# A change to a kernel

A Trainium2 kernel in raw Bass. Each change is traced through the code before it is run; then its result is given, and at the end why.

## The inputs

From the reference program:

~~~python
kernel_name = 'mk_prb_d1_jaxref_r8_9901a1'
~~~

The reference program's inputs, by name, type and shape:

~~~text
L0_attn_x: float32 [2, 512, 256]
L0_attn_Wq: float32 [256, 256]
L0_attn_Wk: float32 [256, 64]
L0_attn_Wv: float32 [256, 64]
L0_attn_Wo: float32 [256, 256]
L0_ffn_SU_ug: float32 [256]
L0_ffn_SU_dp: float32 [1024]
L0_ffn_Wscale_ug: float32 [2048]
L0_ffn_Wscale_dp: float32 [256]
L0_ffn_W_up: float32 [1024, 256]
L0_ffn_W_gate: float32 [1024, 256]
L0_ffn_W_down: float32 [256, 1024]
~~~

## The kernel

This version passes the check below. Parts that the changes do not touch are left out, as marked.

~~~python
from contextlib import ExitStack
import concourse.bass as bass
from concourse import mybir
ALU = mybir.AluOpType
ACT = mybir.ActivationFunctionType
AX = mybir.AxisListType
F32 = mybir.dt.float32
F32R = mybir.dt.float32r
BF16 = mybir.dt.bfloat16
P = 128
B, S, E = 2, 512, 256
TOK = B * S
NH, NKV = 16, 4
D = E // NH
R = NH // NKV
F = 1024
KE = E // P
KF = F // P
C = S // P
T = TOK // P
NG = B * NKV
EPS = 1e-5
SCALE = float(D) ** -0.5
MASKED = -1.0e30
Q_PART = (0, 0, 0, 1, 1, 2)
K_PART = (0, 1, 2, 0, 1, 0)
TERMS = len(Q_PART)
MAX_ROW = TERMS * D
STACK = MAX_ROW + 2
PV_ORDER = (0, 1, 3, 2)
TILES = [(b, what) for b in range(B) for what in ("kv", "q0", "q1", "f0", "f1")]
TILE_BANK = (4, 5, 6, 7, 1, 0, 2, 3, 1, 0)
STACKED = [i for i, (b, what) in enumerate(TILES) if what[0] != "f"]
TURN_BANK = ((0, 1), (2, 3))
V_BANK = (0, 2)
HAD_BANK = (2, 3, 6, 7)
OPENING = [("T", 0), ("H", 0), (0,), (1,), ("V", 0), ("T", 1), (2,), (3,), (4,), (5,), (6,), ("F", 0),
           ("F", 1), (7,), (8,), ("F", 2), (9,), ("V", 1), ("F", 3)]
AHEAD = sum(step[0] == "F" for step in OPENING)
S_UNITS = [(3, (0, 1)), (3, (2, 3)), (0, (0, 1, 2, 3)), (1, (0, 1, 2, 3)), (2, (0, 1)), (2, (2, 3))]
NS = len(S_UNITS)
MT_UNIT = 2
NT = 5
FFN = [(b, n) for b in range(B) for n in range(KF)]
EARLY = 2
H_RING = 3
SLOTS = (NG - EARLY) * NT
PAUSE = 3 * KF
GU_RING = 4
def ffn_bank(u):
    return 4 + 2 * (u % 2)
def t_bank(i):
    return 4 + 2 * (i % 2)
def split_after(slot):
    n, r = divmod(slot + 4, 3)
    return n if r == 0 and n >= 0 else None
LAST_SPLIT = max(split_after(slot) or 0 for slot in range(SLOTS))
POOL_SPLITS = 2
def block_kernel(nc, x, xT, wqkv, wgu, wd, wo, vec, cst, yT, parts_dram):
    with ExitStack() as ctx:
        def sb(name, shape, dt, c=ctx):
            return c.enter_context(nc.sbuf_tensor(name, shape, dt))
        def sem(name):
            return ctx.enter_context(nc.semaphore(name))
        q_stack = sb("q_stack", [P, B * NH, S], BF16)
        k_stack = sb("k_stack", [P, NG, S], BF16)
        v_ones = sb("v_ones", [P, B, C, NKV, 32], F32)
        cst_sb = sb("cst_sb", [P, 3, P], F32)
        ident = cst_sb[:, 0, :]
# ... lines 70 to 82 left out
        mv = sb("mv", [P, T, 2], F32)
        var_eps = sb("var_eps", [P, T], F32)
        rstd = sb("rstd", [P, T], F32)
        rowmax = sb("rowmax", [P, NG, C, R], F32)
        negmax = sb("negmax", [P, NG, C, 2, R], BF16)
        negmaxT = sb("negmaxT", [2 * R, 2, S], BF16)
        recip = sb("recip", [P, C, R], F32)
        wd_b = sb("wd_b", [P, KF, E], F32)
        h_sb = [sb("h_b0", [P, KF, S], F32), None]
        with ExitStack() as c:
            xh = sb("xh", [P, KE, TOK // 2], F32R, c)
            xl = sb("xl", [P, KE, TOK // 2], F32R, c)
            xh1 = sb("xh1", [P, KE, TOK // 2], F32R, c)
            xl1 = sb("xl1", [P, KE, TOK // 2], F32R, c)
        xh, xl = [xh, xh1], [xl, xl1]
        h_sb[1] = sb("h_b1", [P, KF, S], F32)
# ... lines 99 to 104 left out
        with ExitStack() as c:
# ... lines 106 to 114 left out
            fh = sb("fh", [P, KE, TOK], F32R, c)
            fl = sb("fl", [P, KE, TOK], F32R, c)
            silu = sb("silu", [P, 2, S], F32, c)
            up = sb("up", [P, 2, S], F32, c)
        probs = sb("probs", [P, 2, NT, 2 * S], F32)
        acc = sb("acc", [P, KE, TOK], F32)
        o_sb = sb("o_sb", [P, T, E], F32)
        with ExitStack() as c:
            oT_sb = sb("oT_sb", [P, 2, S], F32, c)
        out_sb = sb("out_sb", [P, 2, S], F32)
        h_hi = sb("h_hi", [P, H_RING, S], F32R)
        h_lo = sb("h_lo", [P, H_RING, S], F32R)
        oh = sb("oh", [P, KE, TOK], F32R)
        ol = sb("ol", [P, KE, TOK], F32R)
        wo_sb = sb("wo_sb", [P, KE, E], F32)
        wo_h = sb("wo_h", [P, KE, E], F32R)
        wo_l = sb("wo_l", [P, KE, E], F32R)
        bank = ctx.enter_context(nc.psum_tensor("bank", [P, 8, S], F32))
# ... lines 133 to 139 left out
        st_y = [sem(f"st_y{i}") for i in range(B * KE)]
# ... lines 141 to 161 left out
        negmaxT_done = sem("negmaxT_done")
# ... lines 163 to 167 left out
        w2_hi, w2_lo = sem("w2_hi"), sem("w2_lo")
        h_hi_done, h_lo_done = sem("h_hi_done"), sem("h_lo_done")
        h_used = sem("h_used")
        t_done = sem("t_done")
        exp_done = sem("exp_done")
        probs_masked = sem("probs_masked")
        pv_done = sem("pv_done")
        oT_out = sem("oT_out")
        o_turned = sem("o_turned")
        recip_done, o_done = sem("recip_done"), sem("o_done")
        acc_done = sem("acc_done")
        wo_hi, wo_lo = sem("wo_hi"), sem("wo_lo")
        ot_done = sem("ot_done")
        oh_done, ol_done = sem("oh_done"), sem("ol_done")
        attn_done = sem("attn_done")
        y_done = sem("y_done")
        block = ctx.enter_context(nc.Block())
        def toks(b):
            return slice(b * S, (b + 1) * S)
        @block.sync
        def _(sp):
            x_t = x.rearrange("(t p) e -> p t e", p=P)
            for i in range(2):
                sp.dma_start(x_sb[:, 2 * i:2 * i + 2, :], x_t[:, 2 * i:2 * i + 2, :]).then_inc(ld_x[i], 16)
            sp.dma_start(wd_b[:, :, :], wd.rearrange("(k p) n -> p k n", p=P)).then_inc(ld_wd, 16)
            sp.dma_start(wqkv_sb[:, :, :], wqkv.rearrange("(k p) n -> p k n", p=P)).then_inc(ld_wqkv, 16)
            for i in range(2, 4):
                sp.dma_start(x_sb[:, 2 * i:2 * i + 2, :], x_t[:, 2 * i:2 * i + 2, :]).then_inc(ld_x[i], 16)
            wgu_t = wgu.rearrange("(k p) n -> p k n", p=P)
            def load_gate_up(n):
                if n >= GU_RING:
                    sp.wait_ge(wgu_hi, n - GU_RING + 1)
                    sp.wait_ge(wgu_lo, n - GU_RING + 1)
                sp.dma_start(wgu_sb[:, n % GU_RING, :, :],
                             wgu_t[:, :, n * 2 * P:(n + 1) * 2 * P]).then_inc(ld_wgu[n % GU_RING], 16)
            for n in range(GU_RING):
                load_gate_up(n)
            def store_stack(j):
                b, what = TILES[STACKED[j]]
                sp.wait_ge(tile_first, STACKED[j] + 1)
                sp.wait_ge(part_m, j + 1)
                sp.wait_ge(part_l, j + 1)
                rows = slice(0, 64 if what == "kv" else P)
                sp.dma_start(parts_dram[j, rows], part[rows, j, :, :]).then_inc(st_parts[j], 16)
            def load_stack(j):
                b, what = TILES[STACKED[j]]
                sp.wait_ge(st_parts[j], 16)
                rows = slice(0, 64 if what == "kv" else P)
                src = parts_dram[j, rows].rearrange("(h d) a t -> a d h t", d=D)
                for blk in range(TERMS):
# ... lines 218 to 220 left out
                    else:
                        h0 = b * NH + int(what[1]) * NH // 2
                        dst = q_stack[blk * D:(blk + 1) * D, h0:h0 + NH // 2, :]
                        a = Q_PART[blk]
                    sp.dma_start(dst, src[a]).then_inc(ld_stack[j], 16)
            store_stack(0)
            store_stack(1)
# ... lines 228 to 240 left out
            for g in range(NG):
                sp.wait_ge(negmaxT_done, g + 1)
                for p in range(2):
                    sp.dma_start(q_stack[MAX_ROW + p:MAX_ROW + p + 1, g * R:(g + 1) * R, :],
                                 negmaxT[p * R:(p + 1) * R, g % 2, :]).then_inc(st_max[g], 16)
                if g == NG - EARLY - 1:
                    sp.wait_ge(h_done, len(FFN))
                    sp.dma_start(wo_sb[:, :, :], wo.rearrange("(k p) n -> p k n", p=P)).then_inc(ld_wo, 16)
                    sp.dma_start(acc[:, :, :], xT.rearrange("(k p) n -> p k n", p=P)).then_inc(ld_xT, 16)
            for i in range(B * KE):
                sp.wait_ge(y_done, i + 1)
                b, m = divmod(i, KE)
                sp.dma_start(yT[m * P:(m + 1) * P, toks(b)], out_sb[:, i % 2, :]).then_inc(st_y[i], 16)
            for i in range(B * KE):
                sp.wait_ge(st_y[i], 16)
        @block.gpsimd
        def _(pool):
            pool.memset(half[:, :], -0.5).then_inc(filled, 1)
            pool.wait_ge(filled, 1)
            pool.memset(v_ones[:, :, :, :, :], 1.0).then_inc(filled, 1)
            pool.wait_ge(filled, 2)
            for i in range(T // 2):
                pool.wait_ge(stat_done, 3 * (i + 1))
                pool.tensor_tensor(rstd[:, 2 * i:2 * i + 2], var_eps[:, 2 * i:2 * i + 2], half[:, :],
                                   ALU.pow).then_inc(rstd_done, 1)
                if i == 1:
                    pool.wait_ge(wqkv_hi, 1)
                    pool.wait_ge(ld_wqkv, 16)
                    pool.tensor_tensor(wqkv_l[:, :, :], wqkv_sb[:, :, :], wqkv_h[:, :, :].bitcast(F32),
                                       ALU.subtract).then_inc(wqkv_lo, 1)
            def gate_up_lo(n):
                pool.wait_ge(wgu_hi, n + 1)
                pool.wait_ge(ld_wgu[n % GU_RING], 16 * (n // GU_RING + 1))
                cols = slice(n * 2 * P, (n + 1) * 2 * P)
                pool.tensor_tensor(wgu_l[:, :, cols], wgu_sb[:, n % GU_RING, :, :],
                                   wgu_h[:, :, cols].bitcast(F32), ALU.subtract).then_inc(wgu_lo, 1)
            def hadamard_stage(s):
                src, dst = (wd_b, wd_a) if s % 2 else (wd_a, wd_b)
                if s:
                    pool.wait_ge(stage_done, 2 * s)
                else:
                    pool.wait_ge(had_out, 4)
                a = src[:, :, :].rearrange("p (u two w) n -> p two u (w n)", two=2, w=1 << s)
                o = dst[:, :, :].rearrange("p (u two w) n -> p two u (w n)", two=2, w=1 << s)
                pool.tensor_tensor(o[:, 0], a[:, 0], a[:, 1], ALU.add).then_inc(stage_done, 1)
                pool.tensor_tensor(o[:, 1], a[:, 0], a[:, 1], ALU.subtract).then_inc(stage_done, 1)
            for n in range(5):
                gate_up_lo(n)
# ... lines 289 to 292 left out
            gate_up_lo(7)
            pool.wait_ge(wgu_lo, KF)
            pool.memset(k_stack[MAX_ROW:MAX_ROW + 2, :, :], 1.0).then_inc(filled, 1)
            pool.wait_ge(filled, 3)
            hadamard_stage(2)
            pool.wait_ge(w2_hi, 1)
            pool.tensor_tensor(w2_l[:, :, :], wd_b[:, :, :], w2_h[:, :, :].bitcast(F32),
                               ALU.subtract).then_inc(w2_lo, 1)
            for u in range(KF, len(FFN)):
                b, n = FFN[u]
                pool.wait_ge(h_done, KF)
                pool.wait_ge(silu_done, u + 1)
                pool.wait_ge(up_out, u - KF + 1)
                pool.tensor_tensor(h_sb[b][:, n, :], up[:, u % 2, :], silu[:, u % 2, :],
                                   ALU.mult).then_inc(h_done, 1)
            def split_h(i):
                pool.wait_ge(h_hi_done, i + 1)
                pool.tensor_tensor(h_lo[:, i, :], h_sb[0][:, i, :], h_hi[:, i, :].bitcast(F32),
                                   ALU.subtract).then_inc(h_lo_done, 1)
            for i in range(NG * NT):
                g, k = divmod(i, NT)
                pool.wait_ge(exp_done, i + 1)
                u = probs[:, g % 2, k, :]
                if k < 2:
                    v, pattern = u.rearrange("p (h q) -> p h q", h=2)[:, :, 0:P], [[0, 2], [1, P]]
# ... lines 318 to 320 left out
                else:
                    v, pattern = u.rearrange("p (h q) -> p h q", h=4)[:, :, 0:P], [[0, 4], [1, P]]
                pool.affine_select(out=v, in_=v, pattern=pattern, compare_op=ALU.is_ge, fill=0.0, base=0,
                                   channel_multiplier=-1).then_inc(probs_masked, 1)
                n = split_after(i - EARLY * NT)
                if n in range(POOL_SPLITS):
                    split_h(n)
        @block.scalar
        def _(act):
            act.dma_start(cst_sb[:, :, :], cst.rearrange("(c p) n -> p c n", p=P)).then_inc(ld_cst, 16)
            act.dma_start(vec_sb[:, :], vec).then_inc(ld_vec, 16)
            act.wait_ge(filled, 1)
            act.activation(table_warm[:, :], half[:, 0:1], ACT.Silu)
            act.wait_ge(ld_cst, 16)
            act.copy(ident_bf[:, :], ident).then_inc(consts_cast, 1)
            act.copy(mask_bf[:, :], cst_sb[:, 2, :]).then_inc(consts_cast, 1)
            def gate_up_hi(n):
                act.wait_ge(ld_wgu[n % GU_RING], 16 * (n // GU_RING + 1))
                act.copy(wgu_h[:, :, n * 2 * P:(n + 1) * 2 * P],
                         wgu_sb[:, n % GU_RING, :, :]).then_inc(wgu_hi, 1)
            def x_hi(b, k):
                act.wait_ge(xT_done, KE * b + k + 1)
                act.copy(xh[b][:, k, :], bank[:, TURN_BANK[b][k], :]).then_inc(xh_done, 1)
            def tile_hi(i):
                b, what = TILES[i]
                act.wait_ge(tile_done, i + 1)
                ps = bank[:, TILE_BANK[i], :]
                if what[0] == "f":
                    act.copy(fh[:, int(what[1]), toks(b)], ps).then_inc(tile_first, 1)
                    return
                j = STACKED.index(i)
                if what == "kv":
                    act.copy(vT[64:P, b, :], ps[64:P, :]).then_inc(vT_done, 1)
                    act.copy(part[0:64, j, 0, :], ps[0:64, :]).then_inc(tile_first, 1)
                else:
                    act.copy(part[:, j, 0, :], ps).then_inc(tile_first, 1)
            def mid_part(i):
                if TILES[i][1][0] == "f":
                    return
                j = STACKED.index(i)
                rows = slice(0, 64 if TILES[i][1] == "kv" else P)
                act.wait_ge(tile_rest, i + 1)
                act.copy(part[rows, j, 1, :], rest[rows, j % 2, :]).then_inc(part_m, 1)
            def gate(u):
                b, n = FFN[u]
# ... lines 366 to 378 left out
            for kind, *at in OPENING:
                if kind == "T":
                    x_hi(at[0], 0)
                    x_hi(at[0], 1)
                    if at[0] == 0:
                        act.wait_ge(ld_wqkv, 16)
                        act.copy(wqkv_h[:, :, :], wqkv_sb[:, :, :]).then_inc(wqkv_hi, 1)
                    else:
                        gate_up_hi(0)
# ... lines 388 to 404 left out
            for u in range(AHEAD, len(FFN)):
# ... lines 406 to 408 left out
                if u == KF - 1:
                    act.wait_ge(stage_done, 6)
                    act.copy(w2_h[:, :, :], wd_b[:, :, :]).then_inc(w2_hi, 1)
            def exps(i):
                g, k = divmod(i, NT)
                act.wait_ge(t_done, i + 1)
                if g >= 2:
                    act.wait_ge(pv_done, C * (g - 2) + (1, 1, 3, 3, 4)[k])
                act.activation(probs[:, g % 2, k, :], bank[:, t_bank(i):t_bank(i) + 2, :], ACT.Exp,
                               scale=SCALE).then_inc(exp_done, 1)
            def split_h(i):
                b, n = divmod(i, KF)
                if i >= H_RING:
                    act.wait_ge(h_used, i - H_RING + 1)
                else:
                    act.wait_ge(h_done, len(FFN))
                act.copy(h_hi[:, i % H_RING, :], h_sb[b][:, n, :]).then_inc(h_hi_done, 1)
            act.wait_ge(wgu_lo, KF)
            for i in range(NG * NT):
                exps(i)
                slot = i - EARLY * NT
                if i == 9:
                    act.wait_ge(ld_wo, 16)
                    act.copy(wo_h[:, :, :], wo_sb[:, :, :]).then_inc(wo_hi, 1)
                if split_after(slot) is not None:
                    split_h(split_after(slot))
            def turned_hi(i):
                b, k = divmod(i, KE)
                act.wait_ge(ot_done, i + 1)
                act.copy(oh[:, k, toks(b)], bank[:, 4 + i, :]).then_inc(oh_done, 1)
            split_h(LAST_SPLIT + 1)
            turned_hi(0)
            turned_hi(1)
            for i in range(LAST_SPLIT + 2, B * KF):
                split_h(i)
            turned_hi(2)
            turned_hi(3)
        @block.vector
        def _(dve):
            def statistics(i):
                dve.wait_ge(ld_x[i], 16)
                for t in (2 * i, 2 * i + 1):
                    ins = dve.bn_stats(stats[:, t, :], x_sb[:, t, :])
                ins.then_inc(stat_done, 1)
                dve.wait_ge(stat_done, 3 * i + 1)
                for t in (2 * i, 2 * i + 1):
                    ins = dve.bn_aggr(mv[:, t, :], stats[:, t, :])
                ins.then_inc(stat_done, 1)
                dve.wait_ge(stat_done, 3 * i + 2)
                dve.tensor_scalar(var_eps[:, 2 * i:2 * i + 2], mv[:, 2 * i:2 * i + 2, 1], EPS, None,
                                  ALU.add).then_inc(stat_done, 1)
            def normalise(i):
                dve.wait_ge(rstd_done, i + 1)
                for t in (2 * i, 2 * i + 1):
                    dve.tensor_scalar(x_sb[:, t, :], x_sb[:, t, :], mv[:, t, 0:1], rstd[:, t:t + 1],
                                      ALU.subtract, ALU.mult).then_inc(norm_done, 1)
            def x_lo(b, k):
                dve.wait_ge(xh_done, KE * b + k + 1)
                dve.tensor_tensor(xl[b][:, k, :], bank[:, TURN_BANK[b][k], :], xh[b][:, k, :].bitcast(F32),
                                  ALU.subtract).then_inc(xl_done, 1)
            def tile_lo(i):
                b, what = TILES[i]
                dve.wait_ge(tile_first, i + 1)
                ps = bank[:, TILE_BANK[i], :]
                if what[0] == "f":
                    m = int(what[1])
                    dve.tensor_tensor(fl[:, m, toks(b)], ps, fh[:, m, toks(b)].bitcast(F32),
                                      ALU.subtract).then_inc(tile_rest, 1)
                    return
                j = STACKED.index(i)
# ... lines 479 to 481 left out
                dve.tensor_tensor(rest[rows, j % 2, :], ps[rows, :], part[rows, j, 0, :],
                                  ALU.subtract).then_inc(tile_rest, 1)
            def low_part(i):
                if TILES[i][1][0] == "f":
                    return
                j = STACKED.index(i)
                rows = slice(0, 64 if TILES[i][1] == "kv" else P)
                dve.wait_ge(part_m, j + 1)
                dve.tensor_tensor(part[rows, j, 2, :], rest[rows, j % 2, :], part[rows, j, 1, :],
                                  ALU.subtract).then_inc(part_l, 1)
            def v_out(b):
                dve.wait_ge(v_turned, b + 1)
                dve.wait_ge(filled, 2)
                dve.tensor_copy(v_ones[:, b, :, :, 0:D],
                                bank[:, V_BANK[b], 0:E].rearrange("p (c g d) -> p c g d", c=C, g=NKV)
                                ).then_inc(v_ready, 1)
# ... lines 498 to 509 left out
            for k in range(KE):
                for m in range(KE):
                    dve.tensor_scalar(had[:, k, m * P:(m + 1) * P], cst_sb[:, 1, :], su_ug[:, k:k + 1],
                                      -1.0 if k and m else 1.0, ALU.mult, ALU.mult).then_inc(had_ready, 1)
            dve.tensor_scalar(s_gate[:, :], s_gate_raw, 1.0 / 16, None, ALU.mult).then_inc(scales_ready, 1)
            dve.scalar_tensor_tensor(s_up[:, :], s_up_raw, 1.0 / 16, su_dp, ALU.mult,
                                     ALU.mult).then_inc(scales_ready, 1)
            dve.tensor_scalar(s_dp[:, :], s_dp_raw, 1.0 / 32, None, ALU.mult).then_inc(scales_ready, 1)
            def gated(u):
                b, n = FFN[u]
                dve.wait_ge(up_done, u + 1)
                dve.wait_ge(silu_done, u + 1)
                dve.scalar_tensor_tensor(h_sb[b][:, n, :], bank[:, ffn_bank(u) + 1, :], s_up[:, n:n + 1],
                                         silu[:, u % 2, :], ALU.mult, ALU.mult).then_inc(h_done, 1)
# ... lines 524 to 553 left out
            def turned_max(g, ps):
                if g >= 2:
                    dve.wait_ge(st_max[g - 2], 32)
                dve.tensor_copy(negmaxT[:, g % 2, :], ps.bitcast(BF16)[0:2 * R, 0:S]
                                ).then_inc(negmaxT_done, 1)
                dve.wait_ge(negmaxT_done, g + 1)
                dve.sem_inc(max_done, 1)
            def negated_max(g):
                dve.wait_ge(max_done, NS * (g + 1))
                dve.tensor_scalar(negmax[:, g, :, 0, :], rowmax[:, g, :, :], -1.0, None,
                                  ALU.mult).then_inc(negmax_done, 1)
                dve.wait_ge(negmax_done, 2 * g + 1)
                dve.scalar_tensor_tensor(negmax[:, g, :, 1, :], rowmax[:, g, :, :], -1.0,
                                         negmax[:, g, :, 0, :], ALU.mult, ALU.subtract
                                         ).then_inc(negmax_done, 1)
            for g in range(NG):
# ... lines 570 to 574 left out
                if 2 * g + AHEAD + 1 < KF:
                    gated(2 * g + AHEAD + 1)
            dve.wait_ge(s_done, NG * NS + 1)
            turned_max(NG - 1, bank[:, 1, :])
            def oT(g):
                dve.wait_ge(pv_done, C * (g + 1))
                dve.tensor_copy(oT_sb[:, g % 2, :], bank[:, 0, :]).then_inc(oT_out, 1)
            def normalised(g):
                b, kv = divmod(g, NKV)
                dve.wait_ge(o_turned, g + 1)
                v = bank[:, 1, :].rearrange("p (c r w) -> p c r w", c=C, r=R)
                dve.reciprocal(recip[:, :, :], v[:, :, :, D]).then_inc(recip_done, 1)
                dve.wait_ge(recip_done, g + 1)
                o = o_sb[:, b * C:(b + 1) * C, kv * R * D:(kv + 1) * R * D]
                dve.tensor_tensor(o.rearrange("p c (r d) -> p c r d", r=R), v[:, :, :, 0:D],
                                  recip[:, :, :].unsqueeze(3).to_broadcast([P, C, R, D]),
                                  ALU.mult).then_inc(o_done, 1)
            def split_h(i):
                b, n = divmod(i, KF)
                dve.wait_ge(h_hi_done, i + 1)
                if i == POOL_SPLITS:
                    dve.wait_ge(h_lo_done, i)
                dve.tensor_tensor(h_lo[:, i % H_RING, :], h_sb[b][:, n, :],
                                  h_hi[:, i % H_RING, :].bitcast(F32), ALU.subtract).then_inc(h_lo_done, 1)
            def add_ffn(b):
                dve.wait_ge(h_used, KF * (b + 1))
                dve.wait_ge(ld_xT, 16)
                for m in range(KE):
                    dve.scalar_tensor_tensor(acc[:, m, toks(b)], bank[:, 2 + m, :], s_dp[:, m:m + 1],
                                             acc[:, m, toks(b)], ALU.mult, ALU.add).then_inc(acc_done, 1)
            def turned_lo(i):
                b, k = divmod(i, KE)
                dve.wait_ge(oh_done, i + 1)
                dve.tensor_tensor(ol[:, k, toks(b)], bank[:, 4 + i, :], oh[:, k, toks(b)].bitcast(F32),
                                  ALU.subtract).then_inc(ol_done, 1)
            def result(i):
                b, m = divmod(i, KE)
                dve.wait_ge(attn_done, i + 1)
                dve.wait_ge(acc_done, i + 1)
                if i >= 2:
                    dve.wait_ge(st_y[i - 2], 16)
                dve.tensor_tensor(out_sb[:, i % 2, :], bank[:, 4 + i, :], acc[:, m, toks(b)],
                                  ALU.add).then_inc(y_done, 1)
            oT(0)
            dve.wait_ge(wo_hi, 1)
            dve.tensor_tensor(wo_l[:, :, :], wo_sb[:, :, :], wo_h[:, :, :].bitcast(F32),
                              ALU.subtract).then_inc(wo_lo, 1)
            for slot in range(SLOTS):
                g, k = divmod(slot + EARLY * NT, NT)
                if slot == 3:
                    normalised(0)
                if k == 3:
                    oT(g - 1)
                if slot == PAUSE - 1:
                    add_ffn(0)
                if k == 4:
                    normalised(g - 1)
                if (split_after(slot) or 0) >= POOL_SPLITS:
                    split_h(split_after(slot))
            split_h(LAST_SPLIT + 1)
            turned_lo(0)
            turned_lo(1)
            oT(NG - 1)
            split_h(LAST_SPLIT + 2)
            normalised(NG - 1)
            for i in range(LAST_SPLIT + 3, B * KF):
                split_h(i)
            turned_lo(2)
            turned_lo(3)
            result(0)
            result(1)
            add_ffn(1)
            result(2)
            result(3)
        @block.tensor
        def _(pe):
            def three_passes(out, wh, wl, vh, vl, lo_there=None):
                n = len(wh)
                for k in range(n):
                    pe.matmul(out, wh[k], vh[k], start=k == 0, stop=False)
                    pe.matmul(out, wl[k], vh[k], start=False, stop=False)
                if lo_there:
                    pe.wait_ge(*lo_there)
                for k in range(n):
                    ins = pe.matmul(out, wh[k], vl[k], start=False, stop=k == n - 1)
                return ins
            def turn_x(b):
                if b:
                    pe.wait_ge(had_out, 2)
                for pair in range(C // 2):
                    pe.wait_ge(norm_done, b * C + 2 * (pair + 1))
                    for k in range(KE):
                        for c in (2 * pair, 2 * pair + 1):
                            ins = pe.transpose(bank[:, TURN_BANK[b][k], c * P:(c + 1) * P],
                                               x_sb[:, b * C + c, k * P:(k + 1) * P], ident)
                        if pair == C // 2 - 1:
                            ins.then_inc(xT_done, 1)
# ... lines 672 to 702 left out
            def turn_v(b):
                pe.wait_ge(vT_done, b + 1)
                pe.wait_ge(*((tile_rest, 7) if b else (xl_done, KE)))
                for c in range(C):
                    ins = pe.transpose(bank[:, V_BANK[b], c * 64:(c + 1) * 64],
                                       vT[64:P, b, c * P:(c + 1) * P], ident[64:P, 64:P])
                ins.then_inc(v_turned, 1)
            def gate_or_up(u, which):
# ... lines 711 to 722 left out
                ins = three_passes(bank[:, ffn_bank(u) + which, :], [wgu_h[:, k, m] for k in ks],
                                   [wgu_l[:, k, m] for k in ks], [fh[:, k, toks(b)] for k in ks],
                                   [fl[:, k, toks(b)] for k in ks])
                ins.then_inc(up_done if which else gate_done, 1)
            def hadamard():
                pe.wait_ge(ld_wd, 16)
                for q in range(4):
                    for j in (2 * q, 2 * q + 1):
                        ins = pe.matmul(bank[:, HAD_BANK[q], (j % 2) * E:(j % 2 + 1) * E], cst_sb[:, 1, :],
                                        wd_b[:, j, :], start=True, stop=True)
                    ins.then_inc(had_made, 1)
            def turn_max(g, out):
                pe.wait_ge(negmax_done, 2 * (g + 1))
                for c in range(C):
                    ins = pe.transpose(out.bitcast(BF16)[0:2 * R, c * P:(c + 1) * P],
                                       negmax[:, g, c, :, :].rearrange("p a r -> p (a r)"), ident_bf[:, :])
                return ins
            def scores(g, k):
# ... lines 741 to 746 left out
                if k == 0:
                    pe.wait_ge(ld_stack[3 * b], 16 * TERMS)
                    pe.wait_ge(ld_stack[3 * b + 1 + kv // 2], 16 * TERMS)
                if k == MT_UNIT and g:
                    turn_max(g - 1, bank[:, 2 * (i % 2) + 1, :])
# ... lines 752 to 759 left out
            def transposed_scores(g, k):
                i = g * NT + k
                if i >= 2:
                    pe.wait_ge(exp_done, i - 1)
                else:
                    pe.wait_ge(silu_done, len(FFN))
                    pe.wait_ge(up_out, KF)
                if k == 0:
                    pe.wait_ge(st_max[g], 32)
                    pe.wait_ge(filled, 3)
                u = bank[:, t_bank(i):t_bank(i) + 2, :].rearrange("p u n -> p (u n)")
                if k < 2:
                    blocks = [(2 * k + a, 0, a * S) for a in range(2)]
                elif k < 4:
                    blocks = [(2 * (k - 2) + a, j, a * S + at) for a in range(2) for j, at in ((3, 0), (1, P))]
                else:
                    blocks = [(a, 2, a * 2 * P) for a in range(R)]
                for r, j, at in blocks:
                    ins = pe.matmul(u[:, at:at + S - j * P], k_stack[0:STACK, g, j * P:(j + 1) * P],
                                    q_stack[0:STACK, g * R + r, j * P:S], start=True, stop=True)
                ins.then_inc(t_done, 1)
            def weighted_values(g, j):
                b, kv = divmod(g, NKV)
                pe.wait_ge(probs_masked, g * NT + {0: 2, 1: 4, 3: 4, 2: 5}[j])
                if j == 0 and g:
                    pe.wait_ge(oT_out, g)
                for r in range(R):
                    unit, at = {0: (r // 2, r % 2 * S), 1: (2 + r // 2, r % 2 * S + P),
                                3: (2 + r // 2, r % 2 * S), 2: (4, r * 2 * P)}[j]
                    ins = pe.matmul(bank[32 * r:32 * (r + 1), 0, j * P:S], v_ones[:, b, j, kv, :],
                                    probs[:, g % 2, unit, at:at + S - j * P], start=j == 0, stop=j == 2,
                                    skip_group_check=True)
                ins.then_inc(pv_done, 1)
            def turn_o(g):
                pe.wait_ge(oT_out, g + 1)
                if g:
                    pe.wait_ge(o_done, g)
                for c in range(C):
                    ins = pe.transpose(bank[:, 1, c * P:(c + 1) * P], oT_sb[:, g % 2, c * P:(c + 1) * P], ident)
                ins.then_inc(o_turned, 1)
            def down():
                for b in range(B):
                    if b:
                        pe.wait_ge(acc_done, KE * b)
                    for n in range(KF):
                        i = b * KF + n
                        pe.wait_ge(h_hi_done, i + 1)
                        pe.wait_ge(h_lo_done, i + 1)
                        hi, lo = h_hi[:, i % H_RING, :], h_lo[:, i % H_RING, :]
                        for m in range(KE):
                            out, ms = bank[:, 2 + m, :], slice(m * P, (m + 1) * P)
                            pe.matmul(out, w2_h[:, n, ms], hi, start=n == 0, stop=False)
                            yield
                            pe.matmul(out, w2_l[:, n, ms], hi, start=False, stop=False)
                            yield
                            ins = pe.matmul(out, w2_h[:, n, ms], lo, start=False, stop=n == KF - 1)
                            if m == KE - 1:
                                ins.then_inc(h_used, 1)
                            yield
            def turn_attention(b):
                pe.wait_ge(o_done, NKV * (b + 1))
                pe.wait_ge(exp_done, NG * NT - 1 + b)
                for k in range(KE):
                    for c in range(C):
                        ins = pe.transpose(bank[:, 4 + KE * b + k, c * P:(c + 1) * P],
                                           o_sb[:, b * C + c, k * P:(k + 1) * P], ident)
                    ins.then_inc(ot_done, 1)
            def project_out(b):
                pe.wait_ge(ol_done, KE * (b + 1))
                pe.wait_ge(wo_lo, 1)
                ks = range(KE)
                for m in range(KE):
                    ms = slice(m * P, (m + 1) * P)
                    three_passes(bank[:, 4 + KE * b + m, :], [wo_h[:, k, ms] for k in ks],
                                 [wo_l[:, k, ms] for k in ks], [oh[:, k, toks(b)] for k in ks],
                                 [ol[:, k, toks(b)] for k in ks]).then_inc(attn_done, 1)
            pe.wait_ge(ld_cst, 16)
            for kind, *at in OPENING:
# ... lines 838 to 851 left out
            for g in range(NG):
                for k in range(NS):
# ... lines 854 to 858 left out
                    elif k < NT:
                        transposed_scores(g - (NG - EARLY), k)
            pe.wait_ge(max_done, NG * NS - 1)
            weighted_values(0, 0)
            weighted_values(0, 1)
            pe.wait_ge(max_done, NG * NS)
            turn_max(NG - 1, bank[:, 1, :]).then_inc(s_done, 1)
            weighted_values(0, 3)
            weighted_values(0, 2)
            steps = down()
            pe.wait_ge(w2_lo, 1)
            for slot in range(SLOTS):
                g, k = divmod(slot + EARLY * NT, NT)
                if slot == 3:
                    pe.wait_ge(negmaxT_done, NG)
                    turn_o(0)
                transposed_scores(g, k)
                if slot != PAUSE:
                    next(steps)
                    next(steps)
                if k == 0:
                    weighted_values(g - 1, 0)
                if k == 1:
                    weighted_values(g - 1, 1)
                if k == 2:
                    weighted_values(g - 1, 3)
                    weighted_values(g - 1, 2)
                if k == 4:
                    turn_o(g - 1)
            for _ in range(4):
                next(steps)
            turn_attention(0)
            for j in PV_ORDER:
                weighted_values(NG - 1, j)
            for _ in range(8):
                next(steps)
            turn_o(NG - 1)
            for _ in range(8):
                next(steps)
            turn_attention(1)
            project_out(0)
            for _ in steps:
                pass
            project_out(1)
def kernel(L0_attn_x, L0_attn_Wq, L0_attn_Wk, L0_attn_Wv, L0_attn_Wo, L0_ffn_SU_ug, L0_ffn_SU_dp,
           L0_ffn_Wscale_ug, L0_ffn_Wscale_dp, L0_ffn_W_up, L0_ffn_W_gate, L0_ffn_W_down):
# ... lines 905 to 907 left out
    def tiles(v):
        return np.asarray(v).reshape(-1, P).T
# ... lines 910 to 924 left out
        "vec": np.concatenate([tiles(L0_ffn_SU_ug), tiles(wscale[F:]), tiles(wscale[:F]), tiles(L0_ffn_SU_dp),
                               tiles(L0_ffn_Wscale_dp)], 1),
        "cst": constants.astype(np.float32),
    }
    arrays = {name: np.ascontiguousarray(a) for name, a in arrays.items()}
    nc = bacc.Bacc("TRN2", target_bir_lowering=False, num_devices=1)
    ins = [nc.dram_tensor(f"in_{name}", a.shape, mybir.dt.from_np(a.dtype), kind="ExternalInput").ap()
           for name, a in arrays.items()]
    out = nc.dram_tensor("out_yT", (E, TOK), F32, kind="ExternalOutput").ap()
    parts = nc.dram_tensor("parts", (6, P, 3, S), BF16, kind="Internal").ap()
    block_kernel(nc, *ins, out, parts)
    r = run_bass_kernel_spmd(nc, [{f"in_{name}": a for name, a in arrays.items()}], core_ids=[0])
    return np.ascontiguousarray(r.results[0]["out_yT"].T).reshape(B, S, E)
~~~

## The check

Each version is built for the chip and then run in the instruction-level simulator with its race detector on. The run must end, and the outputs must be finite and agree with the reference within bounds. A version can fail by a data race, a semaphore race, a deadlock, NaN or inf, wrong values, a read of memory that it has not written, or a refusal by the build. The simulator fills memory that was never written with NaN and refuses most reads of bytes that still belong to an earlier tile.

## Change 1, to the kernel above

~~~diff
--- before.py
+++ after.py
@@ -54,9 +54,12 @@
 def split_after(slot):
     n, r = divmod(slot + 4, 3)
     return n if r == 0 and n >= 0 else None
+def o_slot(slot):
+    i, r = divmod(slot - NT - 3, 2 * NT)
+    return i if r == 0 and i >= 0 else None
 LAST_SPLIT = max(split_after(slot) or 0 for slot in range(SLOTS))
 POOL_SPLITS = 2
-def block_kernel(nc, x, xT, wqkv, wgu, wd, wo, vec, cst, yT, parts_dram):
+def block_kernel(nc, x, xT, wqkv, wgu, wd, wo, vec, cst, yT, parts_dram, o_dram):
     with ExitStack() as ctx:
         def sb(name, shape, dt, c=ctx):
             return c.enter_context(nc.sbuf_tensor(name, shape, dt))
@@ -86,7 +89,6 @@
         rowmax = sb("rowmax", [P, NG, C, R], F32)
         negmax = sb("negmax", [P, NG, C, 2, R], BF16)
         negmaxT = sb("negmaxT", [2 * R, 2, S], BF16)
-        recip = sb("recip", [P, C, R], F32)
         wd_b = sb("wd_b", [P, KF, E], F32)
         h_sb = [sb("h_b0", [P, KF, S], F32), None]
         with ExitStack() as c:
@@ -118,7 +120,8 @@
             up = sb("up", [P, 2, S], F32, c)
         probs = sb("probs", [P, 2, NT, 2 * S], F32)
         acc = sb("acc", [P, KE, TOK], F32)
-        o_sb = sb("o_sb", [P, T, E], F32)
+        num = sb("num", [P, 2, S], F32)
+        den = sb("den", [P, 2, S], F32)
         with ExitStack() as c:
             oT_sb = sb("oT_sb", [P, 2, S], F32, c)
         out_sb = sb("out_sb", [P, 2, S], F32)
@@ -173,11 +176,11 @@
         probs_masked = sem("probs_masked")
         pv_done = sem("pv_done")
         oT_out = sem("oT_out")
-        o_turned = sem("o_turned")
+        st_o = [sem(f"st_o{g}") for g in range(NG)]
+        ld_o = [sem(f"ld_o{i}") for i in range(B * KE)]
         recip_done, o_done = sem("recip_done"), sem("o_done")
         acc_done = sem("acc_done")
         wo_hi, wo_lo = sem("wo_hi"), sem("wo_lo")
-        ot_done = sem("ot_done")
         oh_done, ol_done = sem("oh_done"), sem("ol_done")
         attn_done = sem("attn_done")
         y_done = sem("y_done")
@@ -247,6 +250,18 @@
                     sp.wait_ge(h_done, len(FFN))
                     sp.dma_start(wo_sb[:, :, :], wo.rearrange("(k p) n -> p k n", p=P)).then_inc(ld_wo, 16)
                     sp.dma_start(acc[:, :, :], xT.rearrange("(k p) n -> p k n", p=P)).then_inc(ld_xT, 16)
+            for g in range(NG):
+                sp.wait_ge(oT_out, g + 1)
+                sp.dma_start(o_dram[g], oT_sb[:, g % 2, :]).then_inc(st_o[g], 16)
+                if g % 2:
+                    i = g // 2
+                    sp.wait_ge(st_o[g - 1], 16)
+                    sp.wait_ge(st_o[g], 16)
+                    if i >= 2:
+                        sp.wait_ge(ol_done, i - 1)
+                    pair = o_dram[g - 1:g + 1].rearrange("g (r w d) t -> w (g r) d t", w=2, d=D)
+                    sp.dma_start(num[:, i % 2, :], pair[0]).then_inc(ld_o[i], 16)
+                    sp.dma_start(den[:, i % 2, :], pair[1]).then_inc(ld_o[i], 16)
             for i in range(B * KE):
                 sp.wait_ge(y_done, i + 1)
                 b, m = divmod(i, KE)
@@ -306,9 +321,12 @@
                 pool.tensor_tensor(h_sb[b][:, n, :], up[:, u % 2, :], silu[:, u % 2, :],
                                    ALU.mult).then_inc(h_done, 1)
             def split_h(i):
+                b, n = divmod(i, KF)
                 pool.wait_ge(h_hi_done, i + 1)
-                pool.tensor_tensor(h_lo[:, i, :], h_sb[0][:, i, :], h_hi[:, i, :].bitcast(F32),
-                                   ALU.subtract).then_inc(h_lo_done, 1)
+                if i > LAST_SPLIT:
+                    pool.wait_ge(h_lo_done, i)
+                pool.tensor_tensor(h_lo[:, i % H_RING, :], h_sb[b][:, n, :],
+                                   h_hi[:, i % H_RING, :].bitcast(F32), ALU.subtract).then_inc(h_lo_done, 1)
             for i in range(NG * NT):
                 g, k = divmod(i, NT)
                 pool.wait_ge(exp_done, i + 1)
@@ -325,6 +343,8 @@
                 n = split_after(i - EARLY * NT)
                 if n in range(POOL_SPLITS):
                     split_h(n)
+            for i in range(LAST_SPLIT + 1, B * KF):
+                split_h(i)
         @block.scalar
         def _(act):
             act.dma_start(cst_sb[:, :, :], cst.rearrange("(c p) n -> p c n", p=P)).then_inc(ld_cst, 16)
@@ -424,25 +444,23 @@
                     act.wait_ge(h_done, len(FFN))
                 act.copy(h_hi[:, i % H_RING, :], h_sb[b][:, n, :]).then_inc(h_hi_done, 1)
             act.wait_ge(wgu_lo, KF)
+            def attention_hi(i):
+                b, k = divmod(i, KE)
+                act.wait_ge(o_done, i + 1)
+                act.copy(oh[:, k, toks(b)], num[:, i % 2, :]).then_inc(oh_done, 1)
             for i in range(NG * NT):
                 exps(i)
                 slot = i - EARLY * NT
-                if i == 9:
+                if i == EARLY * NT - 1:
                     act.wait_ge(ld_wo, 16)
                     act.copy(wo_h[:, :, :], wo_sb[:, :, :]).then_inc(wo_hi, 1)
                 if split_after(slot) is not None:
                     split_h(split_after(slot))
-            def turned_hi(i):
-                b, k = divmod(i, KE)
-                act.wait_ge(ot_done, i + 1)
-                act.copy(oh[:, k, toks(b)], bank[:, 4 + i, :]).then_inc(oh_done, 1)
-            split_h(LAST_SPLIT + 1)
-            turned_hi(0)
-            turned_hi(1)
-            for i in range(LAST_SPLIT + 2, B * KF):
+                if o_slot(slot + 1) is not None:
+                    attention_hi(o_slot(slot + 1))
+            for i in range(LAST_SPLIT + 1, B * KF):
                 split_h(i)
-            turned_hi(2)
-            turned_hi(3)
+            attention_hi(B * KE - 1)
         @block.vector
         def _(dve):
             def statistics(i):
@@ -578,16 +596,14 @@
             turned_max(NG - 1, bank[:, 1, :])
             def oT(g):
                 dve.wait_ge(pv_done, C * (g + 1))
-                dve.tensor_copy(oT_sb[:, g % 2, :], bank[:, 0, :]).then_inc(oT_out, 1)
-            def normalised(g):
-                b, kv = divmod(g, NKV)
-                dve.wait_ge(o_turned, g + 1)
-                v = bank[:, 1, :].rearrange("p (c r w) -> p c r w", c=C, r=R)
-                dve.reciprocal(recip[:, :, :], v[:, :, :, D]).then_inc(recip_done, 1)
-                dve.wait_ge(recip_done, g + 1)
-                o = o_sb[:, b * C:(b + 1) * C, kv * R * D:(kv + 1) * R * D]
-                dve.tensor_tensor(o.rearrange("p c (r d) -> p c r d", r=R), v[:, :, :, 0:D],
-                                  recip[:, :, :].unsqueeze(3).to_broadcast([P, C, R, D]),
+                if g >= 2:
+                    dve.wait_ge(st_o[g - 2], 16)
+                dve.tensor_copy(oT_sb[:, g % 2, :], bank[:, g % 2, :]).then_inc(oT_out, 1)
+            def divided(i):
+                dve.wait_ge(ld_o[i], 32)
+                dve.reciprocal(den[:, i % 2, :], den[:, i % 2, :]).then_inc(recip_done, 1)
+                dve.wait_ge(recip_done, i + 1)
+                dve.tensor_tensor(num[:, i % 2, :], num[:, i % 2, :], den[:, i % 2, :],
                                   ALU.mult).then_inc(o_done, 1)
             def split_h(i):
                 b, n = divmod(i, KF)
@@ -602,17 +618,16 @@
                 for m in range(KE):
                     dve.scalar_tensor_tensor(acc[:, m, toks(b)], bank[:, 2 + m, :], s_dp[:, m:m + 1],
                                              acc[:, m, toks(b)], ALU.mult, ALU.add).then_inc(acc_done, 1)
-            def turned_lo(i):
+            def attention_lo(i):
                 b, k = divmod(i, KE)
                 dve.wait_ge(oh_done, i + 1)
-                dve.tensor_tensor(ol[:, k, toks(b)], bank[:, 4 + i, :], oh[:, k, toks(b)].bitcast(F32),
+                dve.tensor_tensor(ol[:, k, toks(b)], num[:, i % 2, :], oh[:, k, toks(b)].bitcast(F32),
                                   ALU.subtract).then_inc(ol_done, 1)
             def result(i):
                 b, m = divmod(i, KE)
                 dve.wait_ge(attn_done, i + 1)
                 dve.wait_ge(acc_done, i + 1)
-                if i >= 2:
-                    dve.wait_ge(st_y[i - 2], 16)
+                dve.wait_ge(st_y[i - 2] if i >= 2 else st_o[NG - 2 + i], 16)
                 dve.tensor_tensor(out_sb[:, i % 2, :], bank[:, 4 + i, :], acc[:, m, toks(b)],
                                   ALU.add).then_inc(y_done, 1)
             oT(0)
@@ -621,28 +636,22 @@
                               ALU.subtract).then_inc(wo_lo, 1)
             for slot in range(SLOTS):
                 g, k = divmod(slot + EARLY * NT, NT)
-                if slot == 3:
-                    normalised(0)
                 if k == 3:
                     oT(g - 1)
                 if slot == PAUSE - 1:
                     add_ffn(0)
-                if k == 4:
-                    normalised(g - 1)
+                if o_slot(slot) is not None:
+                    divided(o_slot(slot))
+                if o_slot(slot - 2) is not None:
+                    attention_lo(o_slot(slot - 2))
                 if (split_after(slot) or 0) >= POOL_SPLITS:
                     split_h(split_after(slot))
-            split_h(LAST_SPLIT + 1)
-            turned_lo(0)
-            turned_lo(1)
             oT(NG - 1)
-            split_h(LAST_SPLIT + 2)
-            normalised(NG - 1)
-            for i in range(LAST_SPLIT + 3, B * KF):
-                split_h(i)
-            turned_lo(2)
-            turned_lo(3)
+            attention_lo(B * KE - 2)
             result(0)
             result(1)
+            divided(B * KE - 1)
+            attention_lo(B * KE - 1)
             add_ffn(1)
             result(2)
             result(3)
@@ -781,22 +790,15 @@
             def weighted_values(g, j):
                 b, kv = divmod(g, NKV)
                 pe.wait_ge(probs_masked, g * NT + {0: 2, 1: 4, 3: 4, 2: 5}[j])
-                if j == 0 and g:
-                    pe.wait_ge(oT_out, g)
+                if j == 0 and g >= 2:
+                    pe.wait_ge(oT_out, g - 1)
                 for r in range(R):
                     unit, at = {0: (r // 2, r % 2 * S), 1: (2 + r // 2, r % 2 * S + P),
                                 3: (2 + r // 2, r % 2 * S), 2: (4, r * 2 * P)}[j]
-                    ins = pe.matmul(bank[32 * r:32 * (r + 1), 0, j * P:S], v_ones[:, b, j, kv, :],
+                    ins = pe.matmul(bank[32 * r:32 * (r + 1), g % 2, j * P:S], v_ones[:, b, j, kv, :],
                                     probs[:, g % 2, unit, at:at + S - j * P], start=j == 0, stop=j == 2,
                                     skip_group_check=True)
                 ins.then_inc(pv_done, 1)
-            def turn_o(g):
-                pe.wait_ge(oT_out, g + 1)
-                if g:
-                    pe.wait_ge(o_done, g)
-                for c in range(C):
-                    ins = pe.transpose(bank[:, 1, c * P:(c + 1) * P], oT_sb[:, g % 2, c * P:(c + 1) * P], ident)
-                ins.then_inc(o_turned, 1)
             def down():
                 for b in range(B):
                     if b:
@@ -816,16 +818,9 @@
                             if m == KE - 1:
                                 ins.then_inc(h_used, 1)
                             yield
-            def turn_attention(b):
-                pe.wait_ge(o_done, NKV * (b + 1))
-                pe.wait_ge(exp_done, NG * NT - 1 + b)
-                for k in range(KE):
-                    for c in range(C):
-                        ins = pe.transpose(bank[:, 4 + KE * b + k, c * P:(c + 1) * P],
-                                           o_sb[:, b * C + c, k * P:(k + 1) * P], ident)
-                    ins.then_inc(ot_done, 1)
             def project_out(b):
                 pe.wait_ge(ol_done, KE * (b + 1))
+                pe.wait_ge(exp_done, NG * NT - 1 + b)
                 pe.wait_ge(wo_lo, 1)
                 ks = range(KE)
                 for m in range(KE):
@@ -869,13 +864,12 @@
             pe.wait_ge(w2_lo, 1)
             for slot in range(SLOTS):
                 g, k = divmod(slot + EARLY * NT, NT)
-                if slot == 3:
-                    pe.wait_ge(negmaxT_done, NG)
-                    turn_o(0)
                 transposed_scores(g, k)
                 if slot != PAUSE:
                     next(steps)
                     next(steps)
+                if slot == 0:
+                    pe.wait_ge(negmaxT_done, NG)
                 if k == 0:
                     weighted_values(g - 1, 0)
                 if k == 1:
@@ -883,19 +877,13 @@
                 if k == 2:
                     weighted_values(g - 1, 3)
                     weighted_values(g - 1, 2)
-                if k == 4:
-                    turn_o(g - 1)
-            for _ in range(4):
-                next(steps)
-            turn_attention(0)
-            for j in PV_ORDER:
+            next(steps)
+            next(steps)
+            for j in PV_ORDER[:-1]:
                 weighted_values(NG - 1, j)
-            for _ in range(8):
-                next(steps)
-            turn_o(NG - 1)
-            for _ in range(8):
-                next(steps)
-            turn_attention(1)
+            next(steps)
+            next(steps)
+            weighted_values(NG - 1, PV_ORDER[-1])
             project_out(0)
             for _ in steps:
                 pass
@@ -932,6 +920,7 @@
            for name, a in arrays.items()]
     out = nc.dram_tensor("out_yT", (E, TOK), F32, kind="ExternalOutput").ap()
     parts = nc.dram_tensor("parts", (6, P, 3, S), BF16, kind="Internal").ap()
-    block_kernel(nc, *ins, out, parts)
+    o_parts = nc.dram_tensor("o_parts", (NG, P, S), F32, kind="Internal").ap()
+    block_kernel(nc, *ins, out, parts, o_parts)
     r = run_bass_kernel_spmd(nc, [{f"in_{name}": a for name, a in arrays.items()}], core_ids=[0])
     return np.ascontiguousarray(r.results[0]["out_yT"].T).reshape(B, S, E)
~~~

### Trace

1. The hunks, in diff order.
- `o_slot` gives i at slots 8, 18, 28. `block_kernel` gains `o_dram`.
- `recip` goes (64 bytes per partition). `o_sb` (8 KiB) becomes `num` and `den` (4 KiB each).
- Semaphores: `o_turned` and `ot_done` go; eight `st_o` and four `ld_o` come.
- SP: a new loop stores `oT_sb` to DRAM and reloads pairs into `num`/`den`.
- Pool: `split_h` works on the ring and takes splits 12..15.
- ACT: `attention_hi` replaces `turned_hi`; the tail is reordered.
- DVE: `oT` reads bank g%2; `divided` and `attention_lo` are new; `result` and the tail change.
- PE: `weighted_values` uses bank g%2; `turn_o` and `turn_attention` go; the `negmaxT_done` wait moves to slot 0; `project_out` takes the `exp_done` wait; the tail is reordered.
- Host: DRAM tensor `o_parts`.

2. Constants: SLOTS = 30, PAUSE = 24. `split_after` gives 2 at slot 2, and so on to 11 at slot 29, so LAST_SPLIT = 11. Pool takes 0, 1 and 12..15; DVE takes 2..11. All 16 are covered once.

3. Space: 8 KiB is replaced by 4 + 4 KiB, so later buffers shift only by the 64 bytes of `recip`. Do `num`/`den` overlie buffers still in use from the closed stacks? Their first writer is the SP load at g = 1, after `oT_out` 2. SP has by then passed `sp.wait_ge(h_done, len(FFN))`, so the feed-forward producers and `up` readers are finished, and `oT_out` follows PE's `pv_done`, itself behind `silu_done` and `up_out`. The old `o_sb` stood in the same range. Some of the overlapped buffers are in left-out lines 106 to 114; the printed waits cover the feed-forward phase.

4. Store and reload. `oT(g)` waits `st_o[g - 2]` at 16 before rewriting half g%2, so the store has finished reading. SP waits both `st_o[g - 1]` and `st_o[g]` before reading DRAM, which is the ordering the Trainium skill's DMA page demands of a DMA that reads an earlier one's output. The two loads both add 16 to `ld_o[i]`, and `divided` waits the sum of 32, so no partial count can satisfy it.

5. Does the rearrangement place the right rows? Rows of a group are 32r + w*16 + d. In "g (r w d) t -> w (g r) d t", r = 4 has stride 32*S, and 4*32*S = 128*S is the g stride, so `(g r)` merges to 8 steps. `pair[0]` is [8, 16, 512]: values. `pair[1]` is the upper 16 rows of each 32. `v_ones` was set to 1.0 and overwritten only in `0:D`, so those 16 rows each hold the row sum. Numerator and denominator then match by partition. Partition is (g%2)*64 + r*16 + d, which is the feature kv*R*D + r*D + d within chunk k = i%2, and i = b*KE + k. `oh[:, k, toks(b)]` is therefore right, with tokens already along the free axis.

6. Is a [128, 512] destination against [8, 16, 512] legal? The kernel that passes already issues `q_stack[MAX_ROW + p:...]`, [1, 4, 512], against `negmaxT[p * R:(p + 1) * R, g % 2, :]`, [4, 512]: shapes differ and counts agree. Here both hold 65,536 elements, and the SBUF side steps partitions in dim 0 only.

7. Reuse of `num`/`den`: i = 2 waits `ol_done` 1 and i = 3 waits 2. `attention_lo(i-2)` is the last reader of `num`; it waits `oh_done`, which follows `o_done`, the last use of `den`. Inside `divided`, `recip_done` i+1 separates reciprocal from multiply. ACT waits `o_done` i+1, DVE waits `oh_done` i+1. These counters have one incrementer each.

8. Banks 0 and 1. `weighted_values(g, 0)` for g >= 2 waits `oT_out` g-1, meaning `oT(g-2)` has read the same bank. For g = 1, bank 1 held `turn_max(NG - 1, ...)`; at slot 0 PE waits `negmaxT_done` 8, incremented by the copy out of it, before `weighted_values(1, 0)`. The four r outputs lie in separate quadrants, so each `start=True` at j = 0 clears only its own bits, and j = 0 spans all 512 columns.

9. Banks 4..7. `project_out(0)` writes 4 and 5; exp 38 (even) is their last reader, and `exp_done` 39 covers it. `project_out(1)` writes 6 and 7, waiting `exp_done` 40. `result` waits `attn_done`. Down stays in 2 and 3. `turn_attention` carried the removed `exp_done` wait, and it is restored there.

10. Deadlock, slot 7: ACT does `exps(17)` and waits `o_done` 1. DVE reaches `divided(0)` in slot 8, after `oT(2)`, which needs `pv_done` 12. PE gives that in slot 7: score 17 needs `exp_done` 16, steps 14 and 15 need split 2, and the values need mask 15. None needs anything ACT does after `exps(17)`. DVE's split 4 comes after `divided(0)`. SP has loaded pair 0 since `oT(1)`, slot 3.

11. Slot 17 runs alike: `oT(4)` needs PE slot 17, steps 34 and 35 need split 5 (slot 11). Slot 27: `oT(6)` needs `pv_done` 28 from PE slot 27, whose score 37 needs `exp_done` 36 and whose down steps 52 and 53 need split 8 (slot 20). PE slot 25 needs `acc_done` 2 from `add_ffn(0)` in DVE slot 23, fed by `h_used` 8 after 48 steps in PE slot 23. Pair 2 needs `oT(5)`, slot 23, and `ol_done` 1, slot 10. ACT then proceeds to split 11 in slot 29.

12. Tail of PE: 29*2 = 58 steps in the loop, two more finish n = 9, giving `h_used` 10. That frees ACT's split 12. The next two steps belong to n = 10, whose split came in slot 26. `project_out(0)` needs `ol_done` 2, from DVE slot 20, and `wo_lo`. Split 13 needs `h_used` 11, produced afterwards by `for _ in steps`, which needs Pool's splits, not DVE. ACT then reaches `attention_hi(3)`.

13. Tail of DVE: `oT(7)` waits `pv_done` 32, which PE issues before `project_out(0)`. `attention_lo(2)`, `result(0)`, `result(1)`, `divided(3)` follow; SP loads pair 3 before it waits `y_done`, needing `ol_done` 2. Is `attention_lo(3)` stuck behind `add_ffn(1)`? No: it precedes it, and `h_used` 16 does not wait on DVE. `project_out(1)` gets `ol_done` 4.

14. `h_lo_done` has two incrementers. Pool's splits 0 and 1 come first, DVE waits 2 at i = 2, and Pool at 12 waits 12 by `pool.wait_ge(h_lo_done, i)`. The counts therefore stay ordered. Ring slot 0 at i = 12 was read at i = 9; `h_hi_done` 13 follows ACT's `h_used` 10.

15. `out_sb` takes the bytes of `oT_sb`, same size. `result(0)` waits `st_o[6]` for half 0 and `result(1)` waits `st_o[7]` for half 1, so both stores have read. Results 2 and 3 wait `st_y`.

16. Operands: DVE's new operations are SBUF to SBUF on whole partitions, Pool touches no PSUM, and ACT's copy from SBUF to F32R matches the existing ones. Ten more semaphores is small growth.

17. Weighing: no fault survives. The riskiest access is the SP reload into `num`/`den`, closed by the two `st_o` waits, `ol_done` i-1 and the 32 on `ld_o`. Next is `out_sb` over `oT_sb`, closed by the `st_o` wait in `result`. The residual risk lies in left-out buffers under `num`. The forecast is a pass.

Verdict before the run: it passes the check (chance of passing: 90 in 100).

### Result

The version passed the check.

## Why change 1 passed

A near version failed with a data race:

~~~text
RaceCondition: Single-core race (core 0)
WRITE(out_sb) without proper synchronization with prior op READ(oT_sb) that updates st_o6 to 16, but this WRITE only waited on st_o6 >= 0. The prior op is SDMA packets on HWDGE queue of SP (qSPDynamicHW) engines 0,1,2,3,4,5,6,7,8,9,10,11,12,13,14,15 (#86 on engine 0).
Prior Instruction I-193 :  SP DMACopy wait:S[oT_out]>=7 out=[dt.float32@o_parts_set+393216:[[512, 128], [1, 512]]] in=[dt.float32@oT_sb_set:[[1024, 128], [1, 512]]] queue=qSPDynamicHW mode=Copy oob_is_err=True cce_op=AluOpType.bypass single_packet=False ant_dge_precooked=True  update:S[st_o6]+=16
[cut]
~~~

From that version to this one:

~~~diff
--- before.py
+++ after.py
@@ -628,6 +628,5 @@
                 dve.wait_ge(attn_done, i + 1)
                 dve.wait_ge(acc_done, i + 1)
-                if i >= 2:
-                    dve.wait_ge(st_y[i - 2], 16)
+                dve.wait_ge(st_y[i - 2] if i >= 2 else st_o[NG - 2 + i], 16)
                 dve.tensor_tensor(out_sb[:, i % 2, :], bank[:, 4 + i, :], acc[:, m, toks(b)],
                                   ALU.add).then_inc(y_done, 1)
~~~

`out_sb` is allocated after the inner `ExitStack` that holds `oT_sb` closes, so both take the same bytes, [P, 2, S] of F32. Before the change, PE transposes read `oT_sb`, and `result` came after them through the semaphore chain. Change 1 makes a DMA the reader: `sp.dma_start(o_dram[g], oT_sb[:, g % 2, :]).then_inc(st_o[g], 16)`. A DMA's read is over, for a waiting engine, when its completion semaphore has its full count; that rule is on the skill's DMA page, and the message applies it.

`result(0)` and `result(1)` are the first writers of `out_sb`. Their other waits, `attn_done` and `acc_done`, need `ol_done` 2 on the attention side, hence pairs 0 and 1, and say nothing of the stores for g = 6 and 7. DVE's own `oT(6)` and `oT(7)` waits stop at `st_o[4]` and `st_o[5]`. The line that keeps the version right is `dve.wait_ge(st_y[i - 2] if i >= 2 else st_o[NG - 2 + i], 16)`: `st_o[6]` for half 0, `st_o[7]` for half 1.

The near version had only `if i >= 2:` there. Its message names that pair: the write of `out_sb` against the store's read of `oT_sb`, with `st_o6` waited only to 0.

The trace in hindsight. The forecast was right. Step 15 decided it: it saw `out_sb` on the bytes of `oT_sb` and gave `st_o[6]` and `st_o[7]` as the closing waits, which is the pair in the near version's message. Step 17 ranked that access second, behind the reload into `num`/`den`. One clause of step 12 is false, with no effect on the verdict: `for _ in steps` also runs split 11, whose `h_lo_done` 12 comes from DVE, so "not DVE" there, and "does not wait on DVE" in step 13, hold only for DVE's tail, because DVE does that split in slot 29, before the tail. The recounts hold: 58 steps in the slot loop, `h_used` 10 after two more, `ol_done` 2 for `project_out(0)`. Step 3 rested partly on left-out lines 106 to 114; the pass settles that doubt for the simulator, as it does the reload's layout in steps 5 and 6. Nothing was run on a chip.

To carry over. When a change makes a DMA the reader of a buffer whose bytes a later buffer reuses, check that the first writer of the later buffer is ordered behind that DMA's full completion count, by its own wait or through the semaphore chain, half by half.
